# A change to a kernel

A Trainium2 kernel in raw Bass. Each change is traced through the code before it is run; then its result is given, and at the end why.

## The inputs

From the reference program:

~~~python
kernel_name = 'mk_vit_tower_d1_tok_img1024_r4_73d1cf'
~~~

The reference program's inputs, by name, type and shape:

~~~text
x: float32 [16, 3, 256, 256]
L0_tok_scharr: float32 [2, 1, 3, 3]
L0_attn_w_qkv: float32 [3072, 256]
L0_attn_w_out: float32 [256, 1024]
L0_ffn_sim_matrix: float32 [256, 16]
L0_ffn_gates: float32 [16]
L0_ffn_q_proj: float32 [16, 256, 128]
L0_ffn_k_proj: float32 [16, 256, 128]
L0_ffn_v_proj: float32 [16, 256, 128]
L0_ffn_o_proj: float32 [16, 128, 256]
~~~

## The kernel

This version passes the check below. Parts that the changes do not touch are left out, as marked.

~~~python
from contextlib import ExitStack
import numpy as np
import concourse.bass as bass
from concourse import mybir
F32 = mybir.dt.float32
F32R = mybir.dt.float32r
U32 = mybir.dt.uint32
ALU = mybir.AluOpType
ACT = mybir.ActivationFunctionType
AX_X = mybir.AxisListType.X
P = 128
IMAGES, CHANNELS, ROWS, COLS = 16, 3, 256, 256
TT = ROWS // P
CT = COLS // P
HEADS, HEAD_DIM, WINDOW = 16, 64, 64
HALF = HEAD_DIM // 2
PAIRS = HEADS // 2
GROUPS = HEADS // 4
BLOCKS = ROWS // WINDOW
KEYS = 2 * WINDOW
GROUP_COLS = 3 * 4 * HEAD_DIM
MOVES = 8
GRAY = (0.2989, 0.587, 0.114)
LN_EPS, RMS_EPS = 1e-5, 1e-6
MASKED = -1e9
EXCLUDED = 1e29
EXPERTS, EXPERT_DIM = 16, 128
EXPERT_COLS = 3 * EXPERT_DIM
SCORE_SCALE = float(EXPERT_DIM) ** -0.5
def positive(eng, sem, count):
    if isinstance(count, int) and count <= 0:
        return
    eng.wait_ge(sem, count)
def shape_constants():
    freq = 1.0 / np.float32(10000.0) ** (np.arange(0, HEAD_DIM, 2, dtype=np.float32) / np.float32(HEAD_DIM))
    angle = np.outer(np.arange(ROWS, dtype=np.float32), freq.astype(np.float32)).astype(np.float32)
    cos, sin = np.cos(angle).T, np.sin(angle).T
    cos, sin = np.tile(cos, (4, 1)), np.tile(sin, (4, 1))
# ... lines 39 to 41 left out
    for b in range(BLOCKS):
        for c in range(KEYS):
            key = key_of(b, c)
            for r in range(WINDOW):
                q = WINDOW * b + r
                if q >= key and q - key <= WINDOW:
                    mask[r, b, c] = mask[WINDOW + r, b, c] = 0.0
    row = np.zeros((P, 3, P), np.float32)
    for dy in range(3):
        for m in range(P):
            k = m + dy - 1
            if 0 <= k < P:
                row[k, dy, m] = 1.0
    edge = np.zeros((6, P), np.float32)
    edge[0:3, P - 1] = 1.0
    edge[3:6, 0] = 1.0
    return {"rope": np.stack([rope_q, rope_k], 1).reshape(P, 2, 3, ROWS), "mask": mask, "row": row,
            "edge": edge, "identity": np.eye(P, dtype=np.float32),
            "numbers": np.tile(np.arange(EXPERTS, dtype=np.float32), (P, 1))}
def key_of(block, column):
    if block == 0:
        return column
    if block % 2:
        return WINDOW * (block - 1) + column
    return WINDOW * block + column if column < WINDOW else WINDOW * (block - 1) + column - WINDOW
def reversed_halves(ap):
    (part, (step, two), inner) = ap.ap
    return bass.AP(tensor=ap.tensor, offset=ap.offset + step, ap=[list(part), [-step, two], list(inner)])
def build(nc, x, scharr, scharr_last, w_qkv, w_out, sim, gates, w_moe, w_moe_out, rope, mask, row, edge, identity, numbers, out,
          stop_after_a=False):
    with ExitStack() as ctx:
        def sem(name):
            return ctx.enter_context(nc.semaphore(name))
        def sb(name, shape, dt=F32, scope=ctx):
            return scope.enter_context(nc.sbuf_tensor(name, shape, dt))
        bank = [ctx.enter_context(nc.psum_tensor(f"bank{i}", [P, 512], F32)) for i in range(8)]
# ... lines 78 to 82 left out
        a = lambda name, shape, dt=F32: sb(name, shape, dt, a_scope)
        w_hi = a("w_hi", [P, CT, GROUPS, GROUP_COLS], F32R)
        w_lo = a("w_lo", [P, CT, GROUPS, GROUP_COLS], F32R)
        wo_hi = a("wo_hi", [P, PAIRS, COLS], F32R)
        wo_lo = a("wo_lo", [P, PAIRS, COLS], F32R)
        rope_t = a("rope_t", [P, 2, 3, ROWS])
        mask_t = a("mask_t", [P, BLOCKS, KEYS])
        row_t = a("row_t", [P, 3, P])
        edge_t = a("edge_t", [6, P])
        taps = a("taps", [P, 2, 3, 3])
        edge_taps = a("edge_taps", [6, 2])
        band = a("band", [P, 2, 3, P])
        edge_band = a("edge_band", [6, 2, P])
        x_in = a("x_in", [P, CHANNELS, TT, COLS])
        gray = a("gray", [P, TT, COLS + 2])
        halo = a("halo", [6, TT, COLS])
# ... lines 99 to 107 left out
        other_part = a("other_part", [P, 2, 2, ROWS])
        rotated = a("rotated", [P, 2, 2, 2, ROWS])
        qk = a("qk", [P, PAIRS, 2, ROWS])
        v = a("v", [P, GROUPS, TT, 4 * HEAD_DIM])
        v_cross = a("v_cross", [P, GROUPS, 4 * HEAD_DIM])
        masked = a("masked", [P, 2, BLOCKS, KEYS])
        neg_max = a("neg_max", [P, 2, BLOCKS])
        prob = a("prob", [P, 2, BLOCKS, KEYS])
        total = a("total", [P, 2, BLOCKS])
        inv_total = a("inv_total", [P, 2, BLOCKS])
        prob_t = a("prob_t", [P, 2, BLOCKS, P])
        o_hi = a("o_hi", [P, 2, ROWS], F32R)
        o_lo = a("o_lo", [P, 2, ROWS], F32R)
        scores_bank = bank[0:2]
        q_bank, k_bank = bank[2], bank[3]
        v_bank, o_bank, out_bank, misc_bank = bank[4], bank[5], bank[6], bank[7]
        const_loaded = sem("const_loaded")
        minus_half_set = sem("minus_half_set")
        borders_zero = sem("borders_zero")
        band_part = sem("band_part")
        band_ready = sem("band_ready")
        raw_loaded = [sem(f"raw_loaded{i}") for i in range(2)]
        w_hi_ready = sem("w_hi_ready")
        w_lo_ready = sem("w_lo_ready")
        x_loaded = sem("x_loaded")
        gray_first = sem("gray_first")
        gray_second = sem("gray_second")
        gray_done = sem("gray_done")
        halo_loaded = sem("halo_loaded")
        conv_done = sem("conv_done")
        abs_done = sem("abs_done")
        h_done = sem("h_done")
        stats_done = sem("stats_done")
        moments_done = sem("moments_done")
        spread_done = sem("spread_done")
        rstd_done = sem("rstd_done")
        xn_done = sem("xn_done")
# ... lines 145 to 152 left out
        v_evac = sem("v_evac")
        v_crossed = [sem(f"v_crossed{g}") for g in range(GROUPS)]
        s_done = sem("s_done")
        masked_done = sem("masked_done")
        max_done = sem("max_done")
        exp_done = sem("exp_done")
        recip_done = sem("recip_done")
        norm_done = sem("norm_done")
        t_done = sem("t_done")
        pt_evac = sem("pt_evac")
        o_done = sem("o_done")
        o_hi_done = sem("o_hi_done")
        o_lo_done = sem("o_lo_done")
        out_done = sem("out_done")
        resid_done = sem("resid_done")
        stored = sem("stored")
        CONSTS = 8
        CHUNKS = CT * GROUPS + PAIRS // 2
        raw_slot = [rotated[:, i, :, :, :].rearrange("p a b c -> p (a b c)") for i in range(2)]
        def raw_chunk(n):
            slot = raw_slot[n % 2]
            if n < CT * GROUPS:
                g, ct = n // CT, n % CT
                return (w_qkv[ct * P:(ct + 1) * P, g, :], slot[:, 0:GROUP_COLS], w_hi[:, ct, g, :], w_lo[:, ct, g, :])
            pair = 2 * (n - CT * GROUPS)
            return (w_out[pair * P:(pair + 2) * P, :].rearrange("(a p) c -> p a c", p=P),
                    slot[:, 0:2 * COLS].rearrange("p (a c) -> p a c", a=2),
                    wo_hi[:, pair:pair + 2, :], wo_lo[:, pair:pair + 2, :])
        def tiles(image):
            return bass.ds(image * TT, TT)
        def bodies(eng, body):
            body(0, True, True)
            with eng.Fori(1, IMAGES - 2) as n:
                body(n, True, True)
            body(IMAGES - 2, True, False)
            body(IMAGES - 1, False, False)
        def bodies_a(eng, body):
            body(0, True, True, True)
            with eng.Fori(1, IMAGES - 3) as n:
                body(n, True, True, True)
            body(IMAGES - 3, True, True, False)
            body(IMAGES - 2, True, False, False)
            body(IMAGES - 1, False, False, False)
        block = ctx.enter_context(nc.Block())
        @block.sync
        def _(sp):
            def load_halo(f):
                sp.wait_ge(gray_done, f + 1)
                positive(sp, conv_done, 2 * f)
                for k, (p, t) in enumerate(((0, 1), (P - 1, 0))):
                    src = gray[p:p + 1, t, 0:COLS]
                    shifted = bass.AP(tensor=src.tensor, offset=src.offset, ap=[list(src.ap[0]), [1, 3], [1, COLS]])
                    sp.dma_start(halo[3 * k:3 * k + 3, k, :], shifted).then_inc(halo_loaded, 16)
            def move_rotated(m, g):
                sp.wait_ge(rope_add, 2 * (GROUPS * m + g) + 2)
                for j in range(4):
                    for half in range(2):
                        to = HEAD_DIM * (j % 2) + HALF * half
                        sp.dma_start(qk[to:to + HALF, 2 * g + j // 2, :, :],
                                     rotated[HALF * j:HALF * (j + 1), g % 2, :, half, :]).then_inc(moved[g], 16)
            def move_values(m, g):
                sp.wait_ge(v_evac, GROUPS * m + g + 1)
                sp.dma_start(v_cross[0:WINDOW, g, :], v[0:WINDOW, g, 1, :]).then_inc(v_crossed[g], 16)
                sp.dma_start(v_cross[WINDOW:P, g, :], v[WINDOW:P, g, 0, :]).then_inc(v_crossed[g], 16)
            sp.dma_start(x_in[:, :, :, :], x[0].rearrange("c (t p) w -> p c t w", p=P)).then_inc(x_loaded, 16)
            sp.dma_start(taps[:, :, :, :].rearrange("p a b c -> p (a b c)"),
                         scharr.rearrange("a o b c -> (a o b c)").partition_broadcast(P)).then_inc(const_loaded, 16)
            sp.dma_start(row_t[:, :, :], row).then_inc(const_loaded, 16)
            sp.dma_start(edge_t[:, :], edge).then_inc(const_loaded, 16)
            for k, dy in enumerate((2, 0)):
                sp.dma_start(edge_taps[3 * k:3 * k + 3, :],
                             scharr_last[dy, :, :]).then_inc(const_loaded, 16)
            sp.dma_start(ident[:, :], identity).then_inc(const_loaded, 16)
            sp.dma_start(rope_t[:, :, :, :], rope).then_inc(const_loaded, 16)
            sp.dma_start(mask_t[:, :, :], mask).then_inc(const_loaded, 16)
            for n in range(CHUNKS):
                if n >= 2:
                    sp.wait_ge(w_hi_ready, n - 1)
                    sp.wait_ge(w_lo_ready, n - 1)
                src, slot, _, _ = raw_chunk(n)
                sp.dma_start(slot, src).then_inc(raw_loaded[n % 2], 16)
                if n == 3:
                    load_halo(0)
            for g in range(GROUPS):
                move_rotated(0, g)
                move_values(0, g)
            load_halo(1)
            def body(n, project, edges, load):
                for g in range(GROUPS):
                    if edges and g == 0:
                        load_halo(n + 2)
                    if project:
                        move_rotated(n + 1, g)
                        move_values(n + 1, g)
            bodies_a(sp, body)
            if stop_after_a:
                sp.wait_ge(resid_done, IMAGES)
                sp.dma_start(out.rearrange("b (t p) c -> p (b t) c", p=P), h_all[:, :, :]).then_inc(stored, 16)
                sp.wait_ge(stored, 16)
        @block.gpsimd
        def _(pool):
            nc.gpsimd.memset(minus_half[:, :], -0.5).then_inc(minus_half_set, 1)
            pool.wait_ge(minus_half_set, 1)
            def add_edges(f):
                pool.wait_ge(abs_done, 2 * f + 2)
                nc.gpsimd.tensor_tensor(h_all[:, tiles(f), :], abs_e[:, 0, :, :], abs_e[:, 1, :, :],
                                        ALU.add).then_inc(h_done, 1)
            def inverse_root(f):
                pool.wait_ge(spread_done, f + 1)
                nc.gpsimd.tensor_tensor(rstd[:, :], spread[:, :], minus_half[:, :], ALU.pow).then_inc(rstd_done, 1)
            def rotate(m, g, which):
                pool.wait_ge(rope_mul, 2 * (GROUPS * m + g) + which + 1)
                if which == 0:
                    if g >= 2:
                        pool.wait_ge(moved[g - 2], 16 * MOVES * (m + 1))
                    else:
                        positive(pool, moved[g + 2], 16 * MOVES * m)
                nc.gpsimd.tensor_tensor(rotated[:, g % 2, which, :, :], own_part[:, which, :, :],
                                        other_part[:, which, :, :], ALU.add).then_inc(rope_add, 1)
            def normalise(n, p):
                pool.wait_ge(recip_done, PAIRS * n + p + 1)
                nc.gpsimd.tensor_tensor(prob[:, p % 2, :, :], prob[:, p % 2, :, :],
                                        inv_total[:, p % 2, :].unsqueeze(2).to_broadcast([P, BLOCKS, KEYS]),
                                        ALU.mult).then_inc(norm_done, 1)
            add_edges(0)
            inverse_root(0)
            pool.wait_ge(w_hi_ready, CHUNKS)
            pool.wait_ge(w_lo_ready, CHUNKS)
            for g in range(GROUPS):
                rotate(0, g, 0)
                rotate(0, g, 1)
            add_edges(1)
            inverse_root(1)
            normalise(0, 0)
            def body(n, project, edges, load):
                for p in range(PAIRS):
                    if project:
                        rotate(n + 1, p // 2, p % 2)
                    if project or p < PAIRS - 1:
                        normalise(n, p + 1)
                    if edges and p == 2:
                        add_edges(n + 2)
                    if edges and p == 4:
                        inverse_root(n + 2)
            bodies_a(pool, body)
        @block.scalar
        def _(act):
            def load_image(f):
                positive(act, gray_done, f)
                act.dma_start(x_in[:, :, :, :], x[f].rearrange("c (t p) w -> p c t w", p=P)).then_inc(x_loaded, 16)
            def gray_red(f):
                act.wait_ge(x_loaded, 16 * (f + 1))
                positive(act, conv_done, 2 * f)
                positive(act, halo_loaded, 32 * f)
                nc.scalar.activation(gray[:, :, 1:COLS + 1], x_in[:, 0, :, :], ACT.Copy,
                                     scale=GRAY[0]).then_inc(gray_first, 1)
            def edge_size(f, which):
                act.wait_ge(conv_done, 2 * f + which + 1)
                if which == 0:
                    positive(act, h_done, f)
                src = (v_bank, misc_bank)[which]
                nc.scalar.activation(abs_e[:, which, :, :], src[:, :].rearrange("p (t c) -> p t c", t=TT),
                                     ACT.Abs, scale=0.5).then_inc(abs_done, 1)
            def split_x(f):
                act.wait_ge(xt_done, f + 1)
                positive(act, v_done, GROUPS * f)
                nc.scalar.activation(x_hi[:, :, :], misc_bank[:, :].rearrange("p (t c) -> p t c", t=CT),
                                     ACT.Copy).then_inc(x_hi_done, 1)
            def values(m, g):
                act.wait_ge(v_done, GROUPS * m + g + 1)
                positive(act, o_done, PAIRS * (m - 1) + 2 * g + 2)
                nc.scalar.activation(v[:, g, :, :], v_bank[:, :].rearrange("p (t c) -> p t c", t=TT),
                                     ACT.Copy).then_inc(v_evac, 1)
            def exponent(n, p, blocks):
                if blocks[0] == 0:
                    act.wait_ge(max_done, PAIRS * n + p + 1)
                    positive(act, t_done, PAIRS * n + p - 1)
                for b in blocks:
                    last = nc.scalar.activation(prob[:, p % 2, b, :], masked[:, p % 2, b, :], ACT.Exp,
                                                bias=neg_max[:, p % 2, b:b + 1],
                                                accum_out=total[:, p % 2, b:b + 1])
                if blocks[-1] == BLOCKS - 1:
                    last.then_inc(exp_done, 1)
            def transposed(n, p):
                act.wait_ge(t_done, PAIRS * n + p + 1)
                positive(act, o_done, PAIRS * n + p - 1)
                nc.scalar.activation(prob_t[:, p % 2, :, :],
                                     scores_bank[p % 2][:, :].rearrange("p (b c) -> p b c", b=BLOCKS),
                                     ACT.Copy).then_inc(pt_evac, 1)
            def split_o(n, p):
                act.wait_ge(o_done, PAIRS * n + p + 1)
                nc.scalar.activation(o_hi[:, p % 2, :], o_bank[:, (p % 2) * ROWS:(p % 2 + 1) * ROWS],
                                     ACT.Copy).then_inc(o_hi_done, 1)
            gray_red(0)
            load_image(1)
            for n in range(CHUNKS):
                act.wait_ge(raw_loaded[n % 2], 16 * (n // 2 + 1))
                _, slot, hi, _ = raw_chunk(n)
                nc.scalar.activation(hi, slot, ACT.Copy).then_inc(w_hi_ready, 1)
                if n == 7:
                    edge_size(0, 0)
                    edge_size(0, 1)
            split_x(0)
            gray_red(1)
            load_image(2)
            for g in range(GROUPS):
                values(0, g)
            edge_size(1, 0)
            edge_size(1, 1)
            split_x(1)
            exponent(0, 0, range(BLOCKS))
            def body(n, project, edges, load):
                for p in range(PAIRS):
                    following = project or p < PAIRS - 1
                    if edges and p == 0:
                        gray_red(n + 2)
                    if edges and p == 2:
                        exponent(n, p + 1, range(BLOCKS))
                        edge_size(n + 2, 0)
                        edge_size(n + 2, 1)
                        transposed(n, p)
                    else:
                        if following:
                            exponent(n, p + 1, range(0, 2))
                        transposed(n, p)
                        if edges and p == PAIRS - 1:
                            split_x(n + 2)
                        if following:
                            exponent(n, p + 1, range(2, BLOCKS))
                    split_o(n, p)
                    if project and p % 2:
                        values(n + 1, p // 2)
                    if load and p == 2:
                        load_image(n + 3)
            bodies_a(act, body)
        @block.vector
        def _(dve):
            def gray_green(f):
                dve.wait_ge(gray_first, f + 1)
                nc.vector.scalar_tensor_tensor(out=gray[:, :, 1:COLS + 1], in0=x_in[:, 1, :, :], scalar=GRAY[1],
                                               in1=gray[:, :, 1:COLS + 1], op0=ALU.mult,
                                               op1=ALU.add).then_inc(gray_second, 1)
            def gray_blue(f):
                dve.wait_ge(gray_second, f + 1)
                nc.vector.scalar_tensor_tensor(out=gray[:, :, 1:COLS + 1], in0=x_in[:, 2, :, :], scalar=GRAY[2],
                                               in1=gray[:, :, 1:COLS + 1], op0=ALU.mult,
                                               op1=ALU.add).then_inc(gray_done, 1)
            def layer_stats(f):
                dve.wait_ge(h_done, f + 1)
                for t in range(TT):
                    last = nc.vector.bn_stats(stats[:, t, :], h_all[:, bass.ds(f * TT + t, 1), :])
                last.then_inc(stats_done, 1)
            def layer_moments(f):
                dve.wait_ge(stats_done, f + 1)
                nc.vector.memset(carrier[:, :], 0.0)
                for t in range(TT):
                    last = nc.vector.bn_aggr(moments[:, t, :], stats[:, t, :])
                last.then_inc(moments_done, 1)
                dve.wait_ge(moments_done, f + 1)
                nc.vector.tensor_scalar(spread[:, :], moments[:, :, 1], 1.0 + RMS_EPS, LN_EPS * RMS_EPS,
                                        ALU.mult, ALU.add).then_inc(spread_done, 1)
            def layer_norm(f):
                dve.wait_ge(rstd_done, f + 1)
                positive(dve, xt_done, f)
                for t in range(TT):
                    last = nc.vector.tensor_scalar(xn[:, t:t + 1, :], h_all[:, bass.ds(f * TT + t, 1), :],
                                                   moments[:, t, 0:1], rstd[:, t:t + 1],
                                                   ALU.subtract, ALU.mult)
                last.then_inc(xn_done, 1)
            def split_x(f):
                dve.wait_ge(x_hi_done, f + 1)
                nc.vector.tensor_tensor(x_lo[:, :, :], misc_bank[:, :].rearrange("p (t c) -> p t c", t=CT),
                                        x_hi[:, :, :].bitcast(F32), ALU.subtract).then_inc(x_lo_done, 1)
            def rotate(m, g, which):
                src = (q_bank, k_bank)[which][:, :].rearrange("p (a c) -> p a c", a=2)
                done = 2 * (GROUPS * m + g) + which
                dve.wait_ge(qk_done, done + 1)
                positive(dve, rope_add, done - 1)
                nc.vector.tensor_tensor(own_part[:, which, :, :], src,
                                        rope_t[:, which, 0:1, :].to_broadcast([P, 2, ROWS]), ALU.mult)
                nc.vector.tensor_tensor(other_part[:, which, :, :], reversed_halves(src),
                                        rope_t[:, which, 1:3, :], ALU.mult).then_inc(rope_mul, 1)
            def mask_scores(n, p):
                done = PAIRS * n + p
                dve.wait_ge(s_done, done + 1)
                positive(dve, exp_done, done - 1)
                nc.vector.tensor_tensor(masked[:, p % 2, :, :],
                                        scores_bank[p % 2][:, :].rearrange("p (b c) -> p b c", b=BLOCKS),
                                        mask_t[:, :, :], ALU.add).then_inc(masked_done, 1)
            def row_max(n, p):
                dve.wait_ge(masked_done, PAIRS * n + p + 1)
                nc.vector.tensor_reduce(neg_max[:, p % 2, :], masked[:, p % 2, :, :], AX_X, ALU.max,
                                        negate=True).then_inc(max_done, 1)
            def inverse_total(n, p):
                dve.wait_ge(exp_done, PAIRS * n + p + 1)
                positive(dve, norm_done, PAIRS * n + p - 1)
                nc.vector.reciprocal(inv_total[:, p % 2, :], total[:, p % 2, :]).then_inc(recip_done, 1)
            def split_o(n, p):
                dve.wait_ge(o_hi_done, PAIRS * n + p + 1)
                nc.vector.tensor_tensor(o_lo[:, p % 2, :], o_bank[:, (p % 2) * ROWS:(p % 2 + 1) * ROWS],
                                        o_hi[:, p % 2, :].bitcast(F32), ALU.subtract).then_inc(o_lo_done, 1)
            def residual(n):
                dve.wait_ge(out_done, n + 1)
                nc.vector.tensor_tensor(h_all[:, tiles(n), :], out_bank[:, :].rearrange("p (t c) -> p t c", t=TT),
                                        h_all[:, tiles(n), :], ALU.add).then_inc(resid_done, 1)
            nc.vector.memset(gray[:, :, 0:1], 0.0)
            nc.vector.memset(gray[:, :, COLS + 1:COLS + 2], 0.0)
            nc.vector.memset(halo[:, :, :], 0.0).then_inc(borders_zero, 1)
            gray_green(0)
            gray_blue(0)
            dve.wait_ge(const_loaded, 16 * CONSTS)
            for f in range(2):
                nc.vector.tensor_scalar(edge_band[:, f, :], edge_t[:, :], edge_taps[:, f:f + 1], None, ALU.mult)
            for dy in range(3):
                if dy:
                    dve.wait_ge(band_part, dy)
                for f in range(2):
                    for dx in range(3):
                        tap = taps[:, f, dy, dx:dx + 1]
                        if dy == 0:
                            last = nc.vector.tensor_scalar(band[:, f, dx, :], row_t[:, 0, :], tap, None, ALU.mult)
                        else:
                            last = nc.vector.scalar_tensor_tensor(
                                out=band[:, f, dx, :], in0=row_t[:, dy, :], scalar=tap, in1=band[:, f, dx, :],
                                op0=ALU.mult, op1=ALU.add)
                last.then_inc(band_part if dy < 2 else band_ready, 1)
            for n in range(CHUNKS):
                dve.wait_ge(w_hi_ready, n + 1)
                _, slot, hi, lo = raw_chunk(n)
                nc.vector.tensor_tensor(lo, slot, hi.bitcast(F32), ALU.subtract).then_inc(w_lo_ready, 1)
                if n == CHUNKS - 3:
                    layer_stats(0)
                    layer_moments(0)
            layer_norm(0)
            split_x(0)
            gray_green(1)
            gray_blue(1)
            for g in range(GROUPS):
                rotate(0, g, 0)
                rotate(0, g, 1)
            layer_stats(1)
            layer_moments(1)
            layer_norm(1)
            split_x(1)
            for p in range(2):
                mask_scores(0, p)
                row_max(0, p)
            inverse_total(0, 0)
            def body(n, project, edges, load):
                for p in range(PAIRS):
                    following = project or p < PAIRS - 1
                    if p:
                        split_o(n, p - 1)
                        if following:
                            mask_scores(n, p + 1)
                            row_max(n, p + 1)
                    if project:
                        rotate(n + 1, p // 2, p % 2)
                    if edges and p == PAIRS - 1:
                        split_x(n + 2)
                    if following:
                        inverse_total(n, p + 1)
                    if edges and p == 0:
                        gray_green(n + 2)
                    if edges and p == 1:
                        gray_blue(n + 2)
                    if edges and p == 3:
                        layer_stats(n + 2)
                    if edges and p == 4:
                        layer_moments(n + 2)
                    if edges and p == 5:
                        layer_norm(n + 2)
                split_o(n, PAIRS - 1)
                if project:
                    mask_scores(n, PAIRS + 1)
                    row_max(n, PAIRS + 1)
                residual(n)
            bodies_a(dve, body)
        @block.tensor
        def _(pe):
            def convolve(f, values_before):
                pe.wait_ge(gray_done, f + 1)
                positive(pe, x_lo_done, f)
                for which in range(2):
                    dst = (v_bank, misc_bank)[which]
                    if which == 0:
                        positive(pe, v_evac, values_before)
                    for dx in range(3):
                        nc.tensor.matmul(dst[:, :], band[:, which, dx, :], gray[:, :, dx:dx + COLS],
                                         start=(dx == 0), stop=False)
                pe.wait_ge(halo_loaded, 32 * (f + 1))
                for which in range(2):
                    nc.tensor.matmul((v_bank, misc_bank)[which][:, :], edge_band[:, which, :], halo[:, :, :],
                                     start=False, stop=True).then_inc(conv_done, 1)
            def transpose_x(f):
                pe.wait_ge(xn_done, f + 1)
                for ct in range(CT):
                    for t in range(TT):
                        last = nc.tensor.transpose(misc_bank[:, ct * ROWS + t * P:ct * ROWS + (t + 1) * P],
                                                   xn[:, t, ct * P:(ct + 1) * P], ident[:, :])
                last.then_inc(xt_done, 1)
# ... lines 554 to 560 left out
            def project_qk(m, g, which):
                if g == 0 and which == 0:
                    pe.wait_ge(x_lo_done, m + 1)
                dst = (q_bank, k_bank)[which]
                positive(pe, rope_mul, 2 * (GROUPS * m + g) + which - 1)
                for half in range(2):
                    at = (2 * which + half) * P
                    last = three_passes(
                        dst[:, half * ROWS:(half + 1) * ROWS],
                        [lambda k, w=w: w[:, k, g, at:at + P] for w in (w_hi, w_lo)],
                        [lambda k, t=t: t[:, k, :] for t in (x_hi, x_lo)], CT)
                last.then_inc(qk_done, 1)
            def project_v(m, g, t, edges):
                if t == 0:
                    positive(pe, v_evac, GROUPS * m + g)
                    if edges:
                        pe.wait_ge(abs_done, 2 * (m + 1) + 1)
                at = 4 * P
                last = three_passes(
                    v_bank[:, t * COLS:(t + 1) * COLS],
                    [lambda k, s=s: s[:, k, t * P:(t + 1) * P] for s in (x_hi, x_lo)],
                    [lambda k, w=w: w[:, k, g, at:at + 4 * HEAD_DIM] for w in (w_hi, w_lo)], CT)
                if t == TT - 1:
                    last.then_inc(v_done, 1)
            def scores(n, p):
                pair = p % PAIRS
                for b in range(BLOCKS):
                    for head in range(2):
                        rows = slice(HEAD_DIM * head, HEAD_DIM * (head + 1))
                        if b % 2 or b == 0:
                            first = key_of(b, 0)
                            keys = qk[rows, pair, 1, first:first + KEYS]
                        else:
                            own = qk[rows, pair, 1, WINDOW * b:WINDOW * (b + 1)]
                            keys = bass.AP(tensor=own.tensor, offset=own.offset,
                                           ap=[list(own.ap[0]), [-WINDOW, 2], [1, WINDOW]])
                        last = nc.tensor.matmul(scores_bank[p % 2][rows, b * KEYS:(b + 1) * KEYS],
                                                qk[rows, pair, 0, WINDOW * b:WINDOW * (b + 1)], keys,
                                                start=True, stop=True)
                last.then_inc(s_done, 1)
            def in_place(n, g):
                pe.wait_ge(moved[g], 16 * MOVES * (n + 1))
# ... lines 603 to 621 left out
                            o_bank[HEAD_DIM * head:HEAD_DIM * (head + 1), to:to + WINDOW], vals,
                            prob_t[:, p % 2, b, HEAD_DIM * head:HEAD_DIM * (head + 1)], start=True, stop=True)
                last.then_inc(o_done, 1)
            def project_out(n, p):
                pe.wait_ge(o_lo_done, PAIRS * n + p + 1)
                if p == 0:
                    positive(pe, resid_done, n)
                for t in range(TT):
                    for s, w in ((o_hi, wo_hi), (o_hi, wo_lo), (o_lo, wo_hi)):
                        first = p == 0 and t == 0 and w is wo_hi and s is o_hi
                        last = nc.tensor.matmul(out_bank[:, t * COLS:(t + 1) * COLS],
                                                s[:, p % 2, t * P:(t + 1) * P], w[:, p, :],
                                                start=first, stop=(p == PAIRS - 1), skip_group_check=True)
                if p == PAIRS - 1:
                    last.then_inc(out_done, 1)
            pe.wait_ge(const_loaded, 16 * CONSTS)
            pe.wait_ge(borders_zero, 1)
            pe.wait_ge(band_ready, 1)
            convolve(0, 0)
            transpose_x(0)
            pe.wait_ge(w_lo_ready, CHUNKS)
            for g in range(GROUPS):
                project_qk(0, g, 0)
                project_qk(0, g, 1)
                for t in range(TT):
                    project_v(0, g, t, False)
            convolve(1, GROUPS)
            in_place(0, 0)
            transpose_x(1)
            scores(0, 0)
            scores(0, 1)
            def body(n, project, edges, load):
                for p in range(PAIRS):
                    g, part = p // 2, p % 2
                    if p and (project or p < PAIRS - 1):
                        scores(n, p + 1)
                    if edges and p == 2:
                        convolve(n + 2, GROUPS * (n + 1) + g)
                    if project:
                        project_qk(n + 1, g, part)
                        if p == PAIRS - 1:
                            project_v(n + 1, g, part, False)
                    if part == 0 and (project or g < GROUPS - 1):
                        in_place(n + (g + 1) // GROUPS, (g + 1) % GROUPS)
                    transpose_p(n, p)
                    if project and p < PAIRS - 1:
                        project_v(n + 1, g, part, edges and p == 2)
                    if p:
                        project_out(n, p - 1)
                    if edges and p == PAIRS - 2:
                        transpose_x(n + 2)
                    attend(n, p)
                if project:
                    scores(n, PAIRS + 1)
                project_out(n, PAIRS - 1)
# ... lines 677 to 726 left out
        STEPS = EXPERTS * TT
        DOWNS = EXPERTS // 2 * TT
        M_CHUNKS = EXPERTS + EXPERTS // 4
# ... lines 730 to 784 left out
        def _(sp):
            sp.wait_ge(resid_done, IMAGES)
            sp.dma_start(sim_t[:, :, :], sim.rearrange("(a p) e -> p a e", p=P)).then_inc(m_const_loaded, 16)
            sp.dma_start(gate_t[:, :], gates.partition_broadcast(P)).then_inc(m_const_loaded, 16)
            sp.dma_start(expert_no[:, :], numbers).then_inc(m_const_loaded, 16)
            for n in range(M_CHUNKS):
# ... lines 791 to 793 left out
                src, slot, _, _ = m_chunk(n)
                sp.dma_start(slot, src).then_inc(m_raw_loaded[n % 2], 16)
        @block.gpsimd
        def _(pool):
            pool.wait_ge(resid_done, IMAGES)
            nc.gpsimd.memset(ones[:, :], 1.0).then_inc(ones_set, 1)
            def roots(f):
                pool.wait_ge(m_spread_done, f + 1)
                nc.gpsimd.tensor_tensor(m_rstd[:, :], m_spread[:, :], minus_half[:, :], ALU.pow).then_inc(m_rstd_done, 1)
                pool.wait_ge(m_square_done, f + 1)
                nc.gpsimd.tensor_tensor(m_rnorm[:, :], m_square[:, :], minus_half[:, :], ALU.pow).then_inc(m_rnorm_done, 1)
            roots(0)
            pool.wait_ge(sim_summed, 1)
            nc.gpsimd.tensor_tensor(sim_sq[:, 0, :], sim_sq[:, 1, :],
                                    minus_half[:, 0:1].to_broadcast([P, EXPERTS]), ALU.pow).then_inc(sim_root, 1)
            roots(1)
            def body(b, project, front):
                if front:
                    roots(b + 2)
                pool.wait_ge(down_step, 2 * DOWNS * (b + 1))
                pool.dma_start(out[b].rearrange("(t p) c -> p t c", p=P), result[:, :, :]).then_inc(stored, 16)
            bodies(pool, body)
            pool.wait_ge(stored, 16 * IMAGES)
        @block.scalar
        def _(act):
            def evacuate_x(f):
# ... lines 820 to 822 left out
                nc.scalar.activation(m_x[:, :, :], turn_bank[:, :].rearrange("p (a c) -> p a c", a=CT),
                                     ACT.Copy).then_inc(m_x_done, 1)
            def split_x(f):
                positive(act, step_done, STEPS * f)
                act.wait_ge(m_x_done, f + 1)
                nc.scalar.activation(mx_hi[:, :, :], m_x[:, :, :], ACT.Copy).then_inc(mx_hi_done, 1)
            def router_exponent(f):
                act.wait_ge(router_in, f + 1)
                nc.scalar.activation(active[:, :, :], gated[:, :, :], ACT.Exp).then_inc(router_exp, 1)
# ... lines 832 to 834 left out
            for n in range(M_CHUNKS):
                act.wait_ge(m_raw_loaded[n % 2], 16 * (n // 2 + 1))
                _, slot, hi, _ = m_chunk(n)
                nc.scalar.activation(hi, slot, ACT.Copy).then_inc(m_hi_ready, 1)
                if n == 2:
                    evacuate_x(0)
# ... lines 841 to 846 left out
            def body(b, project, front):
                act.wait_ge(qk_turned, b + 1)
                positive(act, m_scores, b)
                nc.scalar.activation(qkt[:, :, :], turn_bank[:, :].rearrange("p (a c) -> p a c", a=2),
                                     ACT.Copy).then_inc(qkt_done, 1)
                act.wait_ge(m_bias_done, b + 1)
                positive(act, m_turned, b)
                for t in range(TT):
                    last = nc.scalar.activation(m_prob[:, t, :], attn_bank[:, t * ROWS:(t + 1) * ROWS], ACT.Exp,
                                                bias=m_bias[:, 1, t:t + 1], scale=SCORE_SCALE,
                                                accum_out=m_total[:, t:t + 1])
                last.then_inc(m_exp, 1)
                act.wait_ge(m_turned, b + 1)
                nc.scalar.activation(m_prob_t[:, :, :], attn_bank[:, :].rearrange("p (a c) -> p a c", a=TT),
                                     ACT.Copy).then_inc(m_prob_t_done, 1)
                act.wait_ge(mixed, b + 1)
                positive(act, down_done, DOWNS * b)
                nc.scalar.activation(mo_t_hi[:, :], attn_bank[:, 0:ROWS], ACT.Copy).then_inc(mo_hi_done, 1)
                if front:
                    evacuate_x(b + 2)
                    router_exponent(b + 2)
                    split_x(b + 2)
            bodies(act, body)
        @block.vector
        def _(dve):
            def statistics(f):
# ... lines 873 to 882 left out
                nc.vector.tensor_scalar(m_spread[:, :], m_moments[:, :, 1], LN_EPS, None, ALU.add)\
                    .then_inc(m_spread_done, 1)
            def layer_norm(f):
                dve.wait_ge(m_rstd_done, f + 1)
                nc.vector.tensor_tensor(m_square[:, :], m_rstd[:, :], m_rstd[:, :], ALU.mult).then_inc(norm_step, 1)
                positive(dve, m_xt_done, f)
                for t in range(TT):
                    last = nc.vector.tensor_scalar(m_xn[:, t:t + 1, :], h_all[:, bass.ds(f * TT + t, 1), :],
                                                   m_moments[:, t, 0:1], m_rstd[:, t:t + 1],
                                                   ALU.subtract, ALU.mult)
                last.then_inc(m_xn_done, 1)
                dve.wait_ge(norm_step, 4 * f + 3)
                nc.vector.tensor_tensor(m_square[:, :], m_square[:, :], m_moments[:, :, 1], ALU.mult)\
                    .then_inc(norm_step, 1)
                dve.wait_ge(norm_step, 4 * f + 4)
                nc.vector.tensor_scalar(m_square[:, :], m_square[:, :], float(COLS), 1e-24, ALU.mult, ALU.max)\
                    .then_inc(m_square_done, 1)
            def split_x(f):
                dve.wait_ge(mx_hi_done, f + 1)
                nc.vector.tensor_tensor(mx_lo[:, :, :], m_x[:, :, :], mx_hi[:, :, :].bitcast(F32), ALU.subtract)\
                    .then_inc(mx_lo_done, 1)
            ROUTER_STEPS = 12
            def router(f, section):
                base = ROUTER_STEPS * f
                def after(step):
                    dve.wait_ge(router_step, base + step)
# ... lines 909 to 982 left out
            def combine(m, k):
# ... lines 984 to 988 left out
                if e == 0:
                    nc.vector.tensor_scalar(part[:, t, :], src, by, None, ALU.mult).then_inc(combined, 1)
                    return
                dve.wait_ge(combined, done - 1)
# ... lines 993 to 1010 left out
            def split_mixed(b):
                dve.wait_ge(mo_hi_done, b + 1)
                nc.vector.tensor_tensor(mo_t_lo[:, :], attn_bank[:, 0:ROWS], mo_t_hi[:, :].bitcast(F32),
                                        ALU.subtract).then_inc(mo_lo_done, 1)
# ... lines 1015 to 1049 left out
            for n in range(EXPERTS):
                dve.wait_ge(m_hi_ready, n + 1)
                _, slot, hi, lo = m_chunk(n)
                nc.vector.tensor_tensor(lo, slot, hi.bitcast(F32), ALU.subtract).then_inc(m_lo_ready, 1)
                if n == 2:
                    split_x(0)
# ... lines 1056 to 1064 left out
            for n in range(EXPERTS, M_CHUNKS):
                dve.wait_ge(m_hi_ready, n + 1)
                _, slot, hi, lo = m_chunk(n)
                nc.vector.tensor_tensor(lo, slot, hi.bitcast(F32), ALU.subtract).then_inc(m_lo_ready, 1)
            statistics(1)
            layer_norm(1)
# ... lines 1071 to 1074 left out
            def body(b, project, front):
                for k in range(STEPS):
                    if project:
                        combine(b + 1, k)
                    if k == 3:
                        attention_max(b)
                    if k == 6:
                        normalise_shares(b)
                    if k == 11:
                        split_mixed(b)
                    if front and k == 8:
                        statistics(b + 2)
                    if front and k == 12:
                        layer_norm(b + 2)
                    if front and k == 21:
                        router(b + 2, 0)
                    if front and k == 26:
                        router(b + 2, 1)
                    if 13 <= k < 27:
                        add_down(b, k - 13)
                if front:
                    shift_shares(b + 2)
                    split_x(b + 2)
                elif project:
                    nc.vector.tensor_copy(share[:, 0, :, :], share[:, 1, :, :]).then_inc(shifted, 1)
                    dve.wait_ge(shifted, 2 * (b + 2))
                for j in range(DOWNS - 2, DOWNS):
                    add_down(b, j)
            bodies(dve, body)
        @block.tensor
        def _(pe):
            def transpose_x(f):
                pe.wait_ge(m_xn_done, f + 1)
                positive(pe, qkt_done, f - 1)
                for ct in range(CT):
                    for t in range(TT):
                        last = nc.tensor.transpose(turn_bank[:, ct * ROWS + t * P:ct * ROWS + (t + 1) * P],
                                                   m_xn[:, t, ct * P:(ct + 1) * P], ident[:, :])
                last.then_inc(m_xt_done, 1)
# ... lines 1114 to 1188 left out
            def body(b, project, front):
                for k in range(STEPS):
                    if project:
                        expert_step(b + 1, k)
                    if k == 1:
                        transpose_qk(b)
                    if k == 3:
                        token_scores(b)
                    if k == 7:
                        transpose_prob(b)
                    if k == 10:
                        mix_values(b)
                    if front and k == 14:
                        transpose_x(b + 2)
                    if front and k == 19:
                        logits(b + 2)
                    if 12 <= k < 26:
                        down_step_pair(b, k - 12)
                for j in range(DOWNS - 2, DOWNS):
                    down_step_pair(b, j)
            bodies(pe, body)
def layouts(x, scharr, w_qkv, w_out, sim, gates, q_proj, k_proj, v_proj, o_proj):
    inner = HEADS * HEAD_DIM
    halves = [w_qkv[k * inner:(k + 1) * inner].reshape(GROUPS, 4, 2, HALF, COLS).transpose(4, 0, 2, 1, 3)
              .reshape(COLS, GROUPS, 4 * HEAD_DIM) for k in range(2)]
    values = w_qkv[2 * inner:].reshape(GROUPS, 4 * HEAD_DIM, COLS).transpose(2, 0, 1)
# ... lines 1215 to 1226 left out
def kernel(x, L0_tok_scharr, L0_attn_w_qkv, L0_attn_w_out, L0_ffn_sim_matrix, L0_ffn_gates, L0_ffn_q_proj,
# ... lines 1228 to 1234 left out
    args = {name: nc.dram_tensor(f"in_{name}", a.shape, mybir.dt.from_np(a.dtype), kind="ExternalInput").ap()
            for name, a in arrays.items()}
    out = nc.dram_tensor("out", (IMAGES, ROWS, COLS), F32, kind="ExternalOutput").ap()
# ... lines 1238 to 1242 left out
~~~

## The check

Each version is built for the chip and then run in the instruction-level simulator with its race detector on. The run must end, and the outputs must be finite and agree with the reference within bounds. A version can fail by a data race, a semaphore race, a deadlock, NaN or inf, wrong values, a read of memory that it has not written, or a refusal by the build. The simulator fills memory that was never written with NaN and refuses most reads of bytes that still belong to an earlier tile. The race detector takes semaphore waits and drains, with what follows from them, as order. Queue order serves between TensorE's matmuls and transposes, except in the row-tile case below; on another engine it does not order a compute instruction's write after an earlier compute instruction's read, whatever the distance. It also counts as data races, when nothing orders them, two engines on one PSUM bank and 32-partition quadrant, reads included; two matmuls from different row tiles of one tiling mode into one bank and quadrant; and two Pool instructions in which different Q7 cores both read or both write the same 16 partitions, the cores being counted from each operand's start partition. A wait on an engine's compute instruction covers its earlier compute instructions. Most reads of SBUF or PSUM bytes last written under another tensor's name are refused, padding included.

## Change 1, to the kernel above

~~~diff
--- before.py
+++ after.py
@@ -19,6 +19,7 @@
 BLOCKS = ROWS // WINDOW
 KEYS = 2 * WINDOW
 GROUP_COLS = 3 * 4 * HEAD_DIM
+RAW_SLOTS = 5
 MOVES = 8
 GRAY = (0.2989, 0.587, 0.114)
 LN_EPS, RMS_EPS = 1e-5, 1e-6
@@ -121,12 +122,13 @@
         scores_bank = bank[0:2]
         q_bank, k_bank = bank[2], bank[3]
         v_bank, o_bank, out_bank, misc_bank = bank[4], bank[5], bank[6], bank[7]
+        taps_loaded = sem("taps_loaded")
         const_loaded = sem("const_loaded")
         minus_half_set = sem("minus_half_set")
         borders_zero = sem("borders_zero")
         band_part = sem("band_part")
         band_ready = sem("band_ready")
-        raw_loaded = [sem(f"raw_loaded{i}") for i in range(2)]
+        raw_loaded = [sem(f"raw_loaded{i}") for i in range(RAW_SLOTS)]
         w_hi_ready = sem("w_hi_ready")
         w_lo_ready = sem("w_lo_ready")
         x_loaded = sem("x_loaded")
@@ -166,11 +168,12 @@
         out_done = sem("out_done")
         resid_done = sem("resid_done")
         stored = sem("stored")
-        CONSTS = 8
+        TAPS, CONSTS = 5, 3
         CHUNKS = CT * GROUPS + PAIRS // 2
-        raw_slot = [rotated[:, i, :, :, :].rearrange("p a b c -> p (a b c)") for i in range(2)]
+        qk_space = qk[:, :, :, :].rearrange("p a b c -> p (a b c)")
+        raw_slot = [qk_space[:, i * GROUP_COLS:(i + 1) * GROUP_COLS] for i in range(RAW_SLOTS)]
         def raw_chunk(n):
-            slot = raw_slot[n % 2]
+            slot = raw_slot[n % RAW_SLOTS]
             if n < CT * GROUPS:
                 g, ct = n // CT, n % CT
                 return (w_qkv[ct * P:(ct + 1) * P, g, :], slot[:, 0:GROUP_COLS], w_hi[:, ct, g, :], w_lo[:, ct, g, :])
@@ -214,29 +217,33 @@
                 sp.wait_ge(v_evac, GROUPS * m + g + 1)
                 sp.dma_start(v_cross[0:WINDOW, g, :], v[0:WINDOW, g, 1, :]).then_inc(v_crossed[g], 16)
                 sp.dma_start(v_cross[WINDOW:P, g, :], v[WINDOW:P, g, 0, :]).then_inc(v_crossed[g], 16)
-            sp.dma_start(x_in[:, :, :, :], x[0].rearrange("c (t p) w -> p c t w", p=P)).then_inc(x_loaded, 16)
+            def load_chunk(n):
+                if n >= RAW_SLOTS:
+                    sp.wait_ge(w_hi_ready, n - RAW_SLOTS + 1)
+                    sp.wait_ge(w_lo_ready, n - RAW_SLOTS + 1)
+                src, slot, _, _ = raw_chunk(n)
+                sp.dma_start(slot, src).then_inc(raw_loaded[n % RAW_SLOTS], 16)
             sp.dma_start(taps[:, :, :, :].rearrange("p a b c -> p (a b c)"),
-                         scharr.rearrange("a o b c -> (a o b c)").partition_broadcast(P)).then_inc(const_loaded, 16)
-            sp.dma_start(row_t[:, :, :], row).then_inc(const_loaded, 16)
-            sp.dma_start(edge_t[:, :], edge).then_inc(const_loaded, 16)
+                         scharr.rearrange("a o b c -> (a o b c)").partition_broadcast(P)).then_inc(taps_loaded, 16)
+            sp.dma_start(row_t[:, :, :], row).then_inc(taps_loaded, 16)
+            sp.dma_start(edge_t[:, :], edge).then_inc(taps_loaded, 16)
             for k, dy in enumerate((2, 0)):
                 sp.dma_start(edge_taps[3 * k:3 * k + 3, :],
-                             scharr_last[dy, :, :]).then_inc(const_loaded, 16)
+                             scharr_last[dy, :, :]).then_inc(taps_loaded, 16)
+            load_chunk(0)
+            load_chunk(1)
             sp.dma_start(ident[:, :], identity).then_inc(const_loaded, 16)
+            load_halo(0)
+            load_chunk(2)
+            load_chunk(3)
             sp.dma_start(rope_t[:, :, :, :], rope).then_inc(const_loaded, 16)
             sp.dma_start(mask_t[:, :, :], mask).then_inc(const_loaded, 16)
-            for n in range(CHUNKS):
-                if n >= 2:
-                    sp.wait_ge(w_hi_ready, n - 1)
-                    sp.wait_ge(w_lo_ready, n - 1)
-                src, slot, _, _ = raw_chunk(n)
-                sp.dma_start(slot, src).then_inc(raw_loaded[n % 2], 16)
-                if n == 3:
-                    load_halo(0)
+            for n in range(4, CHUNKS):
+                load_chunk(n)
+            load_halo(1)
             for g in range(GROUPS):
                 move_rotated(0, g)
                 move_values(0, g)
-            load_halo(1)
             def body(n, project, edges, load):
                 for g in range(GROUPS):
                     if edges and g == 0:
@@ -276,13 +283,13 @@
                                         ALU.mult).then_inc(norm_done, 1)
             add_edges(0)
             inverse_root(0)
-            pool.wait_ge(w_hi_ready, CHUNKS)
-            pool.wait_ge(w_lo_ready, CHUNKS)
             for g in range(GROUPS):
+                if g == 2:
+                    add_edges(1)
                 rotate(0, g, 0)
                 rotate(0, g, 1)
-            add_edges(1)
-            inverse_root(1)
+                if g == 2:
+                    inverse_root(1)
             normalise(0, 0)
             def body(n, project, edges, load):
                 for p in range(PAIRS):
@@ -343,22 +350,26 @@
                 act.wait_ge(o_done, PAIRS * n + p + 1)
                 nc.scalar.activation(o_hi[:, p % 2, :], o_bank[:, (p % 2) * ROWS:(p % 2 + 1) * ROWS],
                                      ACT.Copy).then_inc(o_hi_done, 1)
+            act.dma_start(x_in[:, :, :, :], x[0].rearrange("c (t p) w -> p c t w", p=P)).then_inc(x_loaded, 16)
             gray_red(0)
             load_image(1)
             for n in range(CHUNKS):
-                act.wait_ge(raw_loaded[n % 2], 16 * (n // 2 + 1))
+                act.wait_ge(raw_loaded[n % RAW_SLOTS], 16 * (n // RAW_SLOTS + 1))
                 _, slot, hi, _ = raw_chunk(n)
                 nc.scalar.activation(hi, slot, ACT.Copy).then_inc(w_hi_ready, 1)
-                if n == 7:
+                if n == 3:
                     edge_size(0, 0)
                     edge_size(0, 1)
-            split_x(0)
-            gray_red(1)
-            load_image(2)
-            for g in range(GROUPS):
-                values(0, g)
+                    gray_red(1)
+                if n == 7:
+                    load_image(2)
+                    split_x(0)
+            values(0, 0)
+            values(0, 1)
             edge_size(1, 0)
             edge_size(1, 1)
+            values(0, 2)
+            values(0, 3)
             split_x(1)
             exponent(0, 0, range(BLOCKS))
             def body(n, project, edges, load):
@@ -458,9 +469,7 @@
             nc.vector.memset(gray[:, :, 0:1], 0.0)
             nc.vector.memset(gray[:, :, COLS + 1:COLS + 2], 0.0)
             nc.vector.memset(halo[:, :, :], 0.0).then_inc(borders_zero, 1)
-            gray_green(0)
-            gray_blue(0)
-            dve.wait_ge(const_loaded, 16 * CONSTS)
+            dve.wait_ge(taps_loaded, 16 * TAPS)
             for f in range(2):
                 nc.vector.tensor_scalar(edge_band[:, f, :], edge_t[:, :], edge_taps[:, f:f + 1], None, ALU.mult)
             for dy in range(3):
@@ -476,23 +485,32 @@
                                 out=band[:, f, dx, :], in0=row_t[:, dy, :], scalar=tap, in1=band[:, f, dx, :],
                                 op0=ALU.mult, op1=ALU.add)
                 last.then_inc(band_part if dy < 2 else band_ready, 1)
+                if dy == 0:
+                    gray_green(0)
+                if dy == 1:
+                    gray_blue(0)
             for n in range(CHUNKS):
                 dve.wait_ge(w_hi_ready, n + 1)
                 _, slot, hi, lo = raw_chunk(n)
                 nc.vector.tensor_tensor(lo, slot, hi.bitcast(F32), ALU.subtract).then_inc(w_lo_ready, 1)
-                if n == CHUNKS - 3:
+                if n == 3:
                     layer_stats(0)
                     layer_moments(0)
-            layer_norm(0)
-            split_x(0)
-            gray_green(1)
-            gray_blue(1)
+                    gray_green(1)
+                    gray_blue(1)
+                if n == 5:
+                    layer_norm(0)
+                if n == 7:
+                    split_x(0)
+            dve.wait_ge(const_loaded, 16 * CONSTS)
             for g in range(GROUPS):
                 rotate(0, g, 0)
+                if g == 2:
+                    layer_stats(1)
+                    layer_moments(1)
                 rotate(0, g, 1)
-            layer_stats(1)
-            layer_moments(1)
-            layer_norm(1)
+                if g == 2:
+                    layer_norm(1)
             split_x(1)
             for p in range(2):
                 mask_scores(0, p)
@@ -634,18 +652,22 @@
                                                 start=first, stop=(p == PAIRS - 1), skip_group_check=True)
                 if p == PAIRS - 1:
                     last.then_inc(out_done, 1)
-            pe.wait_ge(const_loaded, 16 * CONSTS)
             pe.wait_ge(borders_zero, 1)
             pe.wait_ge(band_ready, 1)
             convolve(0, 0)
+            pe.wait_ge(const_loaded, 16 * CONSTS)
             transpose_x(0)
-            pe.wait_ge(w_lo_ready, CHUNKS)
             for g in range(GROUPS):
+                pe.wait_ge(w_lo_ready, CT * (g + 1))
                 project_qk(0, g, 0)
                 project_qk(0, g, 1)
+                if g == 0:
+                    pe.wait_ge(abs_done, 1)
                 for t in range(TT):
-                    project_v(0, g, t, False)
-            convolve(1, GROUPS)
+                    project_v(0, g, t, g == 2)
+                if g == 1:
+                    convolve(1, 2)
+            pe.wait_ge(w_lo_ready, CHUNKS)
             in_place(0, 0)
             transpose_x(1)
             scores(0, 0)
~~~

### Trace

1. Hunks in order.
- `RAW_SLOTS = 5` is new. New semaphore `taps_loaded`; `raw_loaded` grows from 2 to 5.
- `TAPS, CONSTS = 5, 3`. Raw slots move from `rotated` to `qk`.
- sync: x[0] load leaves; `load_chunk` is new; `load_halo(0)` comes after chunk 1, `load_halo(1)` before the moves.
- gpsimd: waits on `w_hi_ready`/`w_lo_ready` removed; `add_edges(1)` and `inverse_root(1)` placed around g == 2.
- scalar: issues x[0]; `edge_size(0)`, `gray_red(1)` at n == 3; `load_image(2)`, `split_x(0)` at n == 7; `edge_size(1)` between `values(0, 1)` and `values(0, 2)`.
- vector: gray steps between band steps; layer work for images 0 and 1 moved into the chunk loop and the rotate loop.
- tensor: per-group weight waits, `abs_done` 1, `convolve(1, 2)` after g == 1.

2. Slot sizes. `qk` holds 8*2*256 = 4096 floats per partition; five slots of GROUP_COLS = 768 take 3840. The w_out chunks use 512. The slots are views of `qk` itself, so no other name owns those bytes.

3. Slot reuse. CHUNKS = 2*4 + 4 = 12. Chunk 5 goes to slot 0 after `w_hi_ready` 1 and `w_lo_ready` 1, which is chunk 0 consumed. Chunk 8 (slot 3) waits for 4; chunk 11 (slot 1) waits for 7, so chunk 6 is consumed. ScalarE waits `16 * (n // RAW_SLOTS + 1)`: chunk 0 at 16, chunk 5 at 32, chunk 11 on `raw_loaded[1]` at 48. Two DMAs in flight on one semaphore could fill each other's counts, as the Trainium skill's DMA page warns, but chunk n+5 is issued only after chunk n was read.

4. Could `move_rotated(0, 0)` overwrite `qk` while chunks are still being read, now that Pool's waits are gone? It waits for `rope_add` 2; Pool's rotate waits for `rope_mul`; VectorE's rotate stands after all twelve `lo` subtractions, each behind `dve.wait_ge(w_hi_ready, n + 1)`. A wait on `rope_mul` covers those earlier VectorE instructions, and through them every ScalarE read. `rotated` has no raw data left, so its first Pool write has no prior reader.

5. Constants. Five DMAs raise `taps_loaded`: taps, row_t, edge_t and two edge_taps, total 80 = 16*5. Three raise `const_loaded`: ident, rope_t, mask_t, total 48. VectorE waits 80 before edge_band and band, and 48 before the first rope_t read. TensorE waits 48 before using ident; convolve(0) needs only `band_ready` and `borders_zero`. Both waits are for full totals.

6. Opening order. ScalarE issues x[0], `gray_red(0)` waits 16. VectorE passes the taps, does dy = 0, then green, dy = 1, then blue. `last` is incremented before each gray call, so `band_part` stays 1, 2 and `band_ready` 1. Sync blocks in `load_halo(0)` at `gray_done` 1 with all five tap loads already issued, so nothing circular. The halo memset precedes gray_blue on VectorE, so `gray_done` also orders the halo DMA after it.

7. The chunk loops. ScalarE after chunk 3 waits `conv_done` 1 and 2; convolve(0) needs halo_loaded 32 and band_ready, neither behind a chunk. Pool adds edges, h_done becomes 1, VectorE at n == 3 proceeds. `gray_green(1)` waits gray_first 2, supplied by `gray_red(1)` at the same ScalarE n == 3, after conv_done 2 and halo_loaded 32, so the old gray is no longer read. `load_image(2)` waits gray_done 2, before which x_in is fully read. At VectorE n == 5 `layer_norm(0)` needs rstd_done 1 from Pool. At ScalarE n == 7 `split_x(0)` needs xt_done 1, which needs xn_done 1 and const_loaded 48; rope and mask were issued before chunk 4. VectorE n == 7 needs x_hi_done 1. No ring here.

8. TensorE groups. Group g reads chunks 2g and 2g+1, covered by `w_lo_ready` at 2(g+1); w_lo at that count implies w_hi. The first `project_qk` also waits x_lo_done 1. The first project_v overwrites v_bank: `abs_done` 1 means the convolution result was read. The w_out chunks wait for 12 before any body.

9. `convolve(1, 2)`. It waits gray_done 2, x_lo_done 1 (ScalarE and VectorE have finished with misc_bank) and v_evac 2 (`values(0, 0)` and `values(0, 1)`, so v_bank is free). Its halo wait of 64 needs `load_halo(1)`, placed before the moves and needing gray_done 2 and conv_done 2. Was it possibly stuck behind chunk 11? That waits for w_lo 7, reached without convolve(1). Then `edge_size(1, 0)` takes conv_done 3 and h_done 1, giving abs_done 3; `project_v(0, 2, 0, True)` waits v_evac 2 and abs_done 2*1+1 = 3. `values(0, 2)` follows edge_size on ScalarE, so the bank hands over in order. Groups 2 and 3 meet v_evac 2 and 3.

10. The g == 2 region. Pool: add_edges(1) needs abs_done 4, then rotate(0,2,0) needs rope_mul 5 and moved[0] at 128, rotate(0,2,1) rope_mul 6, inverse_root(1) spread_done 2. VectorE: rotate(0,2,0) needs rope_add 3 (from group 1), layer_stats(1) h_done 2, rotate(0,2,1) rope_add 4, layer_norm(1) rstd_done 2. Pool never waits on something after layer_norm(1) before raising rstd_done 2. Sync's moved[0] needs only gray_done, conv_done and rope_add 2; moved[1] needs v_evac 1 too, already present.

11. Same-engine rewrites on VectorE, where queue order does not serve. layer_moments(1) rewrites `moments`, read by layer_norm(0): VectorE's split_x(0) has waited x_hi_done 1, behind xt_done and xn_done 1, which covers that read. `stats` is covered by the moments_done 1 wait. `spread` was read by Pool before rstd_done 1, which layer_norm(0) waited for. `rstd` is rewritten by Pool after spread_done 2, later on VectorE than layer_norm(0). `xn` waits xt_done 1. `carrier`'s declaration is left out, but its memset is an old line.

12. Hand-over to the body. transpose_x(1) waits xn_done 2, which stands behind abs_done 4, so misc_bank was read. ScalarE's split_x(1) waits v_done 4 before replacing x_hi, and VectorE follows x_hi_done 2. All counts at body 0 equal the former ones: conv_done 4, abs_done 4, h_done 2, v_evac 4, gray_done 2, halo_loaded 64.

13. Weighing. The left-out `three_passes` and `transpose_p` are not altered. No unordered access, cycle or wrong count was found. The riskiest new access is the reuse of `qk` for raw weights before the moves; it is closed by `pool.wait_ge(rope_mul, ...)` together with the position of the VectorE rotates after the chunk loop. The forecast is that the version passes.

Verdict before the run: it passes the check (chance of passing: 88 in 100).

### Result

The version passed the check.

## Why change 1 passed

A near version failed with a data race:

~~~text
PsumBankConflict: PSUM bank conflict (core 0): PE WRITE(bank4) and the earlier Activation READ(bank4) both use PSUM bank 4, partitions 0-31, and nothing orders them: the earlier instruction is Activation instruction #23 and engine PE is only synchronized with Activation instructions through #22.
Prior Instruction I-714 : ACT Activation wait:S[h_done]>=1 out=[dt.float32@abs_e_set:[[1024, 128], [1, 512]]] in=[dt.float32@bank4_set:[[512, 128], [1, 512]], 0, 0.5, 0] func=ActivationFunctionType.Abs  update:S[abs_done]++1
[cut]
~~~

From that version to this one:

~~~diff
--- before.py
+++ after.py
@@ -285,8 +285,9 @@
             inverse_root(0)
             for g in range(GROUPS):
+                if g == 2:
+                    add_edges(1)
                 rotate(0, g, 0)
                 rotate(0, g, 1)
                 if g == 2:
-                    add_edges(1)
                     inverse_root(1)
             normalise(0, 0)
@@ -505,9 +506,10 @@
             for g in range(GROUPS):
                 rotate(0, g, 0)
-                rotate(0, g, 1)
                 if g == 2:
                     layer_stats(1)
                     layer_moments(1)
-            layer_norm(1)
+                rotate(0, g, 1)
+                if g == 2:
+                    layer_norm(1)
             split_x(1)
             for p in range(2):
@@ -660,6 +662,8 @@
                 project_qk(0, g, 0)
                 project_qk(0, g, 1)
+                if g == 0:
+                    pe.wait_ge(abs_done, 1)
                 for t in range(TT):
-                    project_v(0, g, t, False)
+                    project_v(0, g, t, g == 2)
                 if g == 1:
                     convolve(1, 2)
~~~

The place most easily broken is `v_bank` (bank 4) where `convolve(1, 2)` now stands between value groups 1 and 2. The convolution writes the bank, ScalarE's `edge_size(1, 0)` reads it, and TensorE's `project_v` for group 2 overwrites it. `v_evac` 2 covers ScalarE's compute instructions only through `values(0, 1)`, which precedes that read.

The line that keeps order is `project_v(0, g, t, g == 2)`: at t = 0 it waits `abs_done` 2*(0+1)+1 = 3, raised by `edge_size(1, 0)`. The near version passed `False`. Its message names an `Abs` read of bank 4 waiting `h_done` >= 1, hence image 1. Counting ScalarE's instructions with its three DMAs, this is #23 and `values(0, 1)` is #22, exactly where the message says PE's knowledge stopped. The part of the message shown does not print the PE instruction; by the code it is group 2's first `project_v` write, the next PE write of bank 4 after `convolve(1, 2)`.

The rule comes from the message and the PSUM page: two engines on one bank and quadrant must be ordered. Before the change, `convolve(1, GROUPS)` followed all four groups.

The added `abs_done` 1 wait is redundant: `x_lo_done` 1 already follows both image-0 edge reads.

On a chip. No chip run of this version is shown, and a pass in the simulator leaves that open.

The trace in hindsight. The forecast was right. Step 9 decided it: `v_evac` 2, then `abs_done` 3 before group 2 overwrites bank 4.

Step 10 is false in "needs only gray_done, conv_done and rope_add 2": on sync those moves also stand behind the chunk waits, up to `w_hi_ready` and `w_lo_ready` 11-5+1 = 7; VectorE passes these before its rotates, so no cycle follows. Step 7's "neither behind a chunk" is false for the halo: `load_halo(0)` stands after `load_chunk(0)` and `load_chunk(1)`, which have no wait. Step 5's "needs only `band_ready` and `borders_zero`" holds for the constants alone: `convolve(0, 0)` itself also waits `gray_done` 1 and `halo_loaded` 32.

The result settles, for the simulator, the `qk` reuse of steps 3 and 4 and the rewrites of step 11. Steps 11 and 13 touch left-out lines (`carrier`, `three_passes`, `transpose_p`) without resting on them.

To carry over. When a matmul group is moved between two other users of its PSUM bank, check that the next writer waits for the moved group's own reader, not just for the earlier group's evacuation count.
